# Causal attention with normalised queries and keys, then top-two expert FFN

A Trainium2 kernel in raw Bass, and a series of changes to it. Each change is traced through the code, then its result is given.

Each engine has its own program in one Block, and named semaphores carry every order between engines and DMAs. A first stage normalises x, writes it to DRAM and gathers router logits and norms. Attention then goes batch by batch: PE writes twelve units of scores into two PSUM slots, ACT takes Exp into prob, Pool masks parts of prob, and PE weighs the values in ten chunks that VectorE evacuates and divides. Meanwhile VectorE works out each token's two experts and its row indices, and Pool scatters rows into slot_x for the expert tiles. The expert results return through slot_y and are added to acc, which is stored to out.

## The inputs

The reference program's inputs, by name, type and shape:

~~~text
L0_attn_x: float32 [16, 512, 128]
L0_attn_Wq: float32 [128, 128]
L0_attn_Wk: float32 [128, 128]
L0_attn_Wv: float32 [128, 128]
L0_attn_Wo: float32 [128, 128]
L0_ffn_Wr: float32 [8, 128]
L0_ffn_W1: float32 [8, 512, 128]
L0_ffn_b1: float32 [8, 512]
L0_ffn_W2: float32 [8, 128, 512]
L0_ffn_b2: float32 [8, 128]
~~~

## The kernel

This version passes the check below. Parts that the changes do not touch are left out, as marked.

~~~python
from contextlib import ExitStack
import concourse.bass as bass
from concourse import mybir
P = 128
ALU = mybir.AluOpType
ACT = mybir.ActivationFunctionType
AX = mybir.AxisListType
F32 = mybir.dt.float32
F16 = mybir.dt.float16
I32 = mybir.dt.int32
U16 = mybir.dt.uint16
def build(nc, x, Wq, Wk, Wv, Wo, Wr, W1, b1, W2_, b2, out):
    NB, N, D = x.shape
    E, M, _ = W1.shape
    H, DH = 16, D // 16
    TB = N // P
    T = NB * TB
    QH, NQ = 4, H // 4
    MC = M // P
    HP = P // 2
    TOPK = 2
    FJ = 2
    FT = FJ * P
    FSH = FT.bit_length() - 1
    FFN_TILES = (TOPK * NB * N + E * (FT - 1)) // FT
    SLOTS = FFN_TILES * FT
    HALF = NB // 2
    EARLY = (TOPK * HALF * N - E * (FT - 1) + FT - 1) // FT
    COVER = (TOPK * HALF * N + E * (FT - 1)) // FT
    RETURN0 = COVER + 2
    BACK0 = RETURN0 + 4
    MOVES = TB * TOPK
    MORE = MOVES + 1
    SENT = MOVES + MORE * (HALF - 1)
    LEAD = 4
    SCALE, NORM_EPS, LN_EPS = 8.0, 1e-12, 1e-5
    UP = 64.0
    NQK = 2 * H
    WV0, WEND = E + 2 * D, E + 3 * D
    B1C, W2C, B2C = M, M + MC, 2 * M + MC
    WX = B2C + D
    ST = 4 * TB
    SELECT = 11
    UN, UW = 12, 3 * N
    KEPT = [0, 1, 2, 3, 4, 5, 6, 2, 3, 4, 5, 6]
    TILE_AT = (0, 3, 1, 2)
    CHUNK = E * FT // P
    FULL = {1: [(0, HP, HP, N - HP), (3, 0, N - HP, HP)], 2: [(1, P + HP, P + HP, N - P - HP), (2, 0, 2 * P + HP, P + HP)]}
    MASK_AT = {1: 0, 2: P}
    PIECES = ["p0 p1 0A12", "p2 p3 0B12", "0A13 0B10 0A11", "0B13 0B11 0A10", "0B21 0A22 0B22", "0A23 0B20 0B23",
              "0A21 0A20 1A12", "1B13 1B12 1B10", "1A11 1A10 1A13", "1B11 1A21 1A20", "1B21 1B22 1B20", "1A22 1B23 1A23"]
    WHERE = {piece: (u, j) for u, unit in enumerate(PIECES) for j, piece in enumerate(unit.split())}
    CHUNKS = ["0p", "0A1", "0B1", "0B2", "0A2", "1p", "1A1", "1B1", "1B2", "1A2"]
    CN = len(CHUNKS)
    def units_of(chunk):
        names = [f"p{g}" for g in range(QH)] if chunk[1] == "p" else [f"{chunk}{g}" for g in range(QH)]
        return [WHERE[name][0] for name in names]
    LAST_USE = [max(c for c in range(CN) if u in units_of(CHUNKS[c])) for u in range(UN)]
    MASKS = []
# ... lines 60 to 62 left out
    MASKED = [sum(len(m) for m in MASKS[:u + 1]) for u in range(UN)]
    MN = MASKED[-1]
    WV_PARTS = [(0, 0, QH), (QH * DH, 2 * QH, QH)]
# ... lines 66 to 68 left out
    def row_group(piece):
        return int(piece[3]) if piece[1] == "A" else int(piece[3]) ^ 2
    VW = 2 * DH + 2
    with ExitStack() as ctx:
        def sb(name, shape, dt=F32):
            return ctx.enter_context(nc.sbuf_tensor(name, shape, dt))
        def sem(name):
            return ctx.enter_context(nc.semaphore(name))
        def sems(names):
            return [sem(n) for n in names.split()]
        def pair(name):
            return [sem(f"{name}{s}") for s in range(2)]
        def dram(name, shape, dt=F32):
            return nc.dram_tensor(name, shape, dt).ap()
# ... lines 83 to 85 left out
        slot_y = dram("slot_y", [SLOTS, D])
        chunks = slot_x.rearrange("(c r) d -> c (r d)", r=CHUNK)
        identf = sb("identf", [P, P])
        identh = sb("identh", [P, P], F16)
        before = sb("before", [P, P], F16)
        ones = sb("ones", [P, P], F16)
        barred = sb("barred", [P, HP], F16)
        back = sb("back", [P, E])
        consti = sb("consti", [P, E + 1], I32)
        residue = sb("residue", [P, E], F16)
        wall = sb("wall", [P, WEND])
        wo = sb("wo", [P, D])
        wexp = sb("wexp", [P, E, WX])
# ... lines 99 to 177 left out
        psum = ctx.enter_context(nc.psum_tensor("psum", [P, 8, 512], F32))
# ... lines 179 to 182 left out
        ps_pick = psum[:, 7, 0:FFN_TILES]
        made = sem("made")
        w_in, wv_in, acc_in, b1_in, b2_in, wn_in = sems("w_in wv_in acc_in b1_in b2_in wn_in")
        rows_out = pair("rows_out")
        xs_in, cols_out = [pair("xs_in0"), pair("xs_in1")], [pair("cols_out0"), pair("cols_out1")]
        stats, mv_ready, std_ready, rstd_ready, xn_ready, split_done = sems("stats mv_ready std_ready rstd_ready xn_ready split_done")
        tr_done, xts_ready, joint_done, sq_ready, ss_ready = sems("tr_done xts_ready joint_done sq_ready ss_ready")
        norms_ready, halves, sel, selected = sems("norms_ready halves sel selected")
        blank_made, spared, pad_ready, padded = sems("blank_made spared pad_ready padded")
        wtr_done, wt_ready, btr_done, bt_ready = sems("wtr_done wt_ready btr_done bt_ready")
        r_step, counted, totals_read, placed = sems("r_step counted totals_read placed")
        routed = sem("routed")
        residue_ready, later_ready = sems("residue_ready later_ready")
        gap_exp, = sems("gap_exp")
        pick_ready, picked, plan_ready = sems("pick_ready picked plan_ready")
        xt_in, proj_done, rn_done, qn_done, proj_evac = sems("xt_in proj_done rn_done qn_done proj_evac")
        hi_done, dup_done = sems("hi_done dup_done")
        qk_turned = [sem(f"qk_turned{t}") for t in range(TB)]
        scored, exp_done, masked, lo_done = sems("scored exp_done masked lo_done")
        weighed, o_evac, wo_in, vp_made, vp_ready = sems("weighed o_evac wo_in vp_made vp_ready")
        rs_done, norm_done, ot_ready = sems("rs_done norm_done ot_ready")
        outp_done, added, idx_ready, combined, stored = sems("outp_done added idx_ready combined stored")
        rows_in, moved, xg_in, y_out = pair("rows_in"), pair("moved"), pair("xg_in"), pair("y_out")
        xgt_ready, w1_ready, w2_ready, hid_done = sems("xgt_ready w1_ready w2_ready hid_done")
        gelu_done, y_done, ys_ready = sems("gelu_done y_done ys_ready")
        block = ctx.enter_context(nc.Block())
        def some(count):
            return not isinstance(count, int) or count > 0
        def counted_by(eng, count):
            return count if isinstance(count, int) else eng.to_reg(count)
        def known(i, value):
            return isinstance(i, int) and i == value
        def at(i, n=1):
            return slice(i, i + n) if isinstance(i, int) else bass.ds(i, n)
        def tile_of(b, i):
            return i if known(b, 0) else TILE_AT[i]
        def batch_rows(t, b):
            return t.rearrange("b (t p) d -> p (b t) d", p=P)[:, at(TB * b, TB), :]
        def batch_cols(b):
            return xn_cols.rearrange("b d n -> d b n")[:, at(b), :].rearrange("d b n -> d (b n)")
        def tile_rows(t, k):
            return t.rearrange("(u p) d -> p u d", p=P)[:, at(FJ * k, FJ), :]
        def stage_a(eng, step):
# ... lines 226 to 230 left out
            for i in range(NB // 2 - 2, NB // 2):
                step(i, i % 2, i // 2)
        def attention(eng, body, between, each=False):
            for b in range(HALF if each else 3):
                body(b, b % 2)
# ... lines 236 to 257 left out
        def _(sp):
            def load_x(i, par):
                for s in range(2):
                    if some(2 * i + s - 3):
                        sp.wait_ge(xn_ready, 2 * i + s - 3)
                    sp.dma_start(xs[:, par, s], batch_rows(x, 2 * i + s)).then_inc(xs_in[par][s], 16)
# ... lines 264 to 283 left out
            load_x(0, 0)
            sp.dma_start(wall[:, 0:E], Wr.rearrange("e d -> d e"), allow_slow_non_contiguous=True).then_inc(w_in, 16)
            sp.dma_start(wall[:, E:E + D], Wq).then_inc(w_in, 16)
            sp.dma_start(wall[:, E + D:WV0], Wk).then_inc(w_in, 16)
# ... lines 288 to 291 left out
            stage_a(sp, step)
            def load_xt(b):
                if some(TB * b):
                    sp.wait_ge(proj_done, TB * b)
                sp.dma_start(xt[:], batch_cols(b)).then_inc(xt_in, 16)
# ... lines 297 to 310 left out
            for s in range(2):
                for par in range(2):
                    sp.wait_ge(cols_out[par][s], 16 * (NB // 4))
                sp.wait_ge(rows_out[s], 16 * (NB // 2))
            def load_rows(m, j):
                if some(8 * MOVES * (m - j)):
                    sp.wait_ge(moved[j], 8 * MOVES * (m - j))
                sp.dma_start(halves_of_rows[:, j, 0], batch_rows(xn_rows, m)).then_inc(rows_in[j], 16)
            def turn_qk(b, i, par):
                t = tile_of(b, i)
                tiles, units = counted_by(sp, TB * b + i + 1), counted_by(sp, UN * (b - 1))
                sp.wait_ge(made, 1)
                sp.wait_ge(dup_done, tiles)
                if some(b - 1):
                    sp.wait_ge(scored, units)
                sp.wait_ge(made, 1)
                to = qks[:, par].rearrange("p s q n -> p (s q) n")[:, :, t * P:(t + 1) * P]
                sp.dma_start_transpose(to, dup[:, t].rearrange("p s h c -> p (s h c)")).then_inc(qk_turned[t], 16)
            for t in range(TB):
                turn_qk(0, t, 0)
            sp.wait_ge(norms_ready, NB)
            load_rows(0, 0)
            load_rows(1, 1)
            load_xt(1)
            def load_acc(first, tiles):
                acc_rows = x.rearrange("b (t p) d -> p (b t) d", p=P)
                sp.dma_start(acc[:, first:first + tiles, :], acc_rows[:, first:first + tiles, :]).then_inc(acc_in, 16)
            load_acc(0, T // 2)
            def store_out(m):
                sp.wait_ge(added, m + 1)
                sp.dma_start(batch_rows(out, m), acc[:, at(TB * m, TB), :]).then_inc(stored, 16)
            rows_at = {(1, 1): 2, (2, 1): 3, (3, 1): 4, (4, 1): 5, (5, 0): 6, (5, 3): 7, (6, 3): 8, (7, 3): 9}
            def rows_due(b, t):
                if (b, t) in rows_at:
                    load_rows(rows_at[b, t], rows_at[b, t] % 2)
            def load_tile(k, s):
                if some(k - 1):
                    sp.wait_ge(xgt_ready, k - 1)
                sp.dma_start_transpose(xg[:, s], slot_x[FT * k:FT * (k + 1), :] if isinstance(k, int)
                                       else slot_x[bass.ds(FT * k, FT), :]).then_inc(xg_in[s], 16)
            def first_tiles():
                for j in range(2):
                    sp.wait_ge(moved[j], 8 * MOVES * HALF)
                for k in range(2):
                    load_tile(k, k)
            def body(b, par, second=False, last=False):
                if not last:
                    for t in range(TB):
                        if not second:
                            rows_due(b, t)
                        if t == TB - 1 and known(b, HALF - 1):
                            first_tiles()
                        turn_qk(b + 1, t, 1 - par)
                    if not (known(b, HALF - 1) or known(b, NB - 2)):
                        load_xt(b + 2)
                if not second:
                    rows_due(b, TB)
                else:
                    if not known(b, HALF):
                        count = counted_by(sp, MOVES * (b - 1))
                        sp.wait_ge(made, 1)
                        sp.wait_ge(combined, count)
                        store_out(b - HALF - 1)
                        store_out(b - 2)
            def store_tile(k, s):
                sp.wait_ge(ys_ready, k + 1)
                sp.dma_start(tile_rows(slot_y, k), ys[:, s]).then_inc(y_out[s], 16)
# ... lines 378 to 406 left out
            for h in range(2):
                sp.wait_ge(added, NB + h)
                first = TB * (NB - 1) + TB // 2 * h
                half = batch_rows(out, NB - 1)[:, TB // 2 * h:TB // 2 * (h + 1), :]
                sp.dma_start(half, acc[:, first:first + TB // 2, :]).then_inc(stored, 16)
            sp.wait_ge(stored, 16 * (NB + 1))
        @block.gpsimd
        def _(pool):
            pool.memset(identf[:], 1.0)
            pool.memset(identh[:], 1.0)
            pool.memset(before[:], 1.0)
            pool.memset(barred[:], 0.0)
            pool.memset(v[:], 0.0)
            pool.iota(consti[:, 0:E], pattern=[[-1, E]], base=E, channel_multiplier=0)
            pool.iota(consti[:, E:], pattern=[[1, 1]], base=0, channel_multiplier=FT)
            pool.iota(chunk_i[:], pattern=[[-P // E, E]], base=-P // E, channel_multiplier=1)
            pool.memset(my_expert[:], 1.0)
            pool.memset(upto[:], 0.0)
            pool.memset(weight[:], 1.0)
            pool.memset(ones[:], 1.0).then_inc(made, 1)
            pool.wait_ge(made, 1)
            for m in (identf, identh):
                pool.affine_select(out=m[:], in_=m[:], compare_op=ALU.is_equal, fill=0.0, base=0,
                                   pattern=[[-1, P]], channel_multiplier=1)
            pool.affine_select(out=before[:], in_=before[:], compare_op=ALU.is_gt, fill=0.0, base=0,
                               pattern=[[1, P]], channel_multiplier=-1)
            pool.affine_select(out=barred[:], in_=barred[:], compare_op=ALU.is_ge, fill=-60000.0, base=HP,
                               pattern=[[1, HP]], channel_multiplier=-1).then_inc(made, 1)
            pool.affine_select(out=my_expert[:], in_=my_expert[:], compare_op=ALU.is_ge, fill=0.0, base=0,
                               pattern=[[-P // E, E]], channel_multiplier=1).then_inc(blank_made, 1)
            pool.tensor_copy(my_chunk[:], chunk_i[:])
            pool.tensor_copy(back[:], consti[:, 0:E])
            pool.tensor_copy(tile_at[:], consti[:, E:])
            pool.memset(weight[:, E - 1:E], 1.0 - E)
            pool.memset(weight[:, 2 * E - 1:2 * E], 1.0 - E)
            pool.memset(weight[:, 3 * E - 1:3 * E], 0.0)
            pool.memset(v[:, :, :, DH:DH + 1], 1.0)
            pool.wait_ge(blank_made, 1)
            pool.affine_select(out=barred[0:HP, :], in_=barred[0:HP, :], compare_op=ALU.is_ge, fill=-60000.0, base=0,
                               pattern=[[1, HP]], channel_multiplier=-1)
            pool.affine_select(out=my_expert[:], in_=my_expert[:], compare_op=ALU.is_gt, fill=0.0, base=P // E,
                               pattern=[[P // E, E]], channel_multiplier=-1)
            pool.memset(cnt[:], 0.0).then_inc(made, 1)
            pool.memset(blank, 0.0).then_inc(blank_made, 1)
            pool.wait_ge(residue_ready, 2)
            pool.wait_ge(xn_ready, 2)
            for c in range(T * E // P):
                same = residue[:].rearrange("p (a e) -> p a e", a=1).broadcast_to([P, T, E])
                ins = pool.affine_select(out=later[:, c], in_=same, compare_op=ALU.is_gt, fill=0.0, base=-P * c,
                                         pattern=[[E, T], [1, E]], channel_multiplier=-1)
            ins.then_inc(later_ready, 1)
            def sum_squares(i, par):
# ... lines 459 to 461 left out
                for s in range(2):
# ... lines 463 to 475 left out
                    if some(b - 1):
                        pool.wait_ge(norms_ready, b - 1)
                    pool.tensor_tensor(sums[:, s], quarter_sums[:, :, :, 0], quarter_sums[:, :, :, 1], ALU.add)\
                        .then_inc(ss_ready, 1)
            def step(i, par, j):
                if not known(i, 0):
                    sum_squares(i - 1, 1 - par)
# ... lines 483 to 489 left out
            pool.wait_ge(vp_made, 1)
            pool.memset(vp[0:HP, :, :, DH:DH + 1], 1.0).then_inc(vp_made, 1)
            pool.wait_ge(vp_made, 2)
            pool.memset(vp[HP:P, :, :, VW - 1:VW], 1.0).then_inc(vp_made, 1)
            pool.wait_ge(vp_made, 3)
            def pad_last_tiles():
                pool.wait_ge(pad_ready, 1)
                pool.wait_ge(spared, 16)
                pool.indirect_dma_start(chunks, bass.IndirectOffsetOnAxis(ap=pad_at[:], axis=0), blank.bitcast(U16), None)\
                    .then_inc(padded, 16)
            def move(m, j, o, back, early=False):
                if o == 0:
                    before_it = 8 * MOVES * ((NB + m if back else m) - j)
# ... lines 503 to 522 left out
            def exps_done(count):
                count = counted_by(pool, count)
                pool.wait_ge(made, 1)
                pool.wait_ge(exp_done, count)
            def mask(b, k):
                for kind, first, n in MASKS[k]:
                    exps_done(UN * b + k + 1)
                    spot = MASK_AT[kind]
                    p = prob[:, KEPT[k], first * N:(first + n) * N]
                    p = p.rearrange("p (r c) -> p r c", r=n)[:, :, spot:spot + P]
                    pool.affine_select(out=p, in_=p, compare_op=ALU.is_ge, fill=0.0, base=HP,
                                       pattern=[[0, n], [0, 2], [1, HP]], channel_multiplier=-1).then_inc(masked, 1)
            SENDS = (0, 1, 3, 4, 5, 6, 8, 9, 11)
            BACKS = (0, 1, 3, 4, 6, 7, 9, 10)
            def send(b, k):
                if k in SENDS:
                    piece = MOVES + MORE * (b - 1) + SENDS.index(k)
                    move(piece // MOVES, piece // MOVES % 2, piece % MOVES, False)
            def body(b, par, second=False, last=False):
                if known(b, HALF):
                    for s in range(2):
                        pool.wait_ge(y_out[s], 16 * ((FFN_TILES + 1 - s) // 2))
                if known(b, 0):
                    pad_last_tiles()
                for k in range(UN):
                    mask(b, k)
                    if known(b, 0) and k == 5:
                        pool.wait_ge(routed, 1)
                        pool.wait_ge(padded, 16)
                    if not second and not known(b, 0):
                        send(b, k)
                        continue
                    order = [[BACKS.index(u)] if u in BACKS else [] for u in range(UN)]
                    if known(b, 0):
                        order = [[], [], [], [], [], [0], [1, 2], [3], [4, 5], [6], [7], []]
                    if last:
                        order = [[0, 1], [2, 3], [4, 5], [6, 7]] + [[]] * (UN - 4)
                    for o in order[k]:
                        move(b, par, o, second)
            def at_tile(k, phase):
                if phase == 0:
# ... lines 564 to 603 left out
        def _(act):
            def deviation(i):
                for s in range(2):
                    act.wait_ge(mv_ready, 2 * i + s + 1)
                    act.activation(std[:, s], mv[:, s, :, 1], ACT.Sqrt).then_inc(std_ready, 1)
# ... lines 609 to 622 left out
            def roots(i):
                for s in range(2):
                    act.wait_ge(ss_ready, 2 * i + s + 1)
                    act.activation(norms[:, at(TB * (2 * i + s), TB), :], sums[:, s], ACT.Sqrt, scale=1.0 / UP ** 2)\
                        .then_inc(norms_ready, 1)
            def step(i, par, j):
                for s in range(2):
# ... lines 630 to 652 left out
            for i in range(NB // 2 - 3, NB // 2):
                roots(i)
            def body(b, par, second=False, last=False):
                for k in range(UN):
                    act.wait_ge(scored, UN * b + k + 1)
                    sharing = [u for u in range(UN) if KEPT[u] == KEPT[k]]
                    if sharing[0] < k:
                        act.wait_ge(weighed, CN * b + LAST_USE[sharing[0]] + 1)
                    elif not known(b, 0):
                        act.wait_ge(weighed, CN * (b - 1) + LAST_USE[sharing[-1]] + 1)
                    act.activation(prob[:, KEPT[k], :], score[k % 2], ACT.Exp, scale=SCALE / UP ** 2)\
                        .then_inc(exp_done, 1)
            def gelus(k, s):
                for c in range(MC):
# ... lines 667 to 671 left out
                    act.activation(hs[:, s, c, :], psum[:, 2 * s + c // 2, (c % 2) * FT:(c % 2 + 1) * FT],
                                   ACT.Gelu, bias=ws[:, s, B1C + c:B1C + c + 1]).then_inc(gelu_done, 1)
            def between():
                act.wait_ge(selected, T // ST)
                act.activation(gapx[:, 0, :], gap[:], ACT.Exp).then_inc(gap_exp, 1)
                expert_tiles(act, gelus)
            attention(act, body, between)
        @block.tensor
        def _(pe):
            pe.wait_ge(made, 2)
            def joint(i, par):
                for s in range(2):
                    pe.wait_ge(xts_ready, 2 * i + s + 1)
                    for t in range(TB):
# ... lines 686 to 688 left out
                        pe.matmul(psum[:, 2 + t, 0:WV0], xts[:, par, s, t * P:(t + 1) * P], wall[:, 0:WV0],
                                  start=True, stop=True).then_inc(joint_done, 1)
            def step(i, par, j):
                for s in range(2):
# ... lines 693 to 712 left out
            def project(b, i):
# ... lines 714 to 716 left out
                if not known(b, 0):
                    if i == 0 and known(b, 1):
                        pe.wait_ge(routed, 1)
                    if i == 0 and some(b - 2):
                        pe.wait_ge(added, b - 2)
# ... lines 722 to 725 left out
            pairs = [v[:, i].rearrange("p (m j) x -> p m (j x)", j=2) for i in range(2)]
            def queries(ap, kt, first, cols):
                ap = ap[:, first:first + cols]
                return ap.rearrange("p (a c) -> p a c", c=HP)[:, ::-1, :] if kt == 2 else ap
            def scores(b, par, k):
                n = UN * b + k
                if k == 0:
                    for t in range(TB):
                        pe.wait_ge(qk_turned[t], 16 * (b + 1))
                if some(n - 1):
                    pe.wait_ge(exp_done, n - 1)
                s = score[k % 2]
                names = PIECES[k].split()
                if names[0][0] == "p":
                    bias = barred[:].rearrange("p (a c) -> p a c", a=1).broadcast_to([P, 2 * TB, HP])
                    for j in range(2):
                        pe.matmul(s[:, j * N:(j + 1) * N], identh[:], bias, start=True, stop=False, skip_group_check=True)
                    for c in range(2 * TB):
                        o, kt = c // TB, c % TB
                        low = slice(kt * P, kt * P + HP)
                        for side in range(2):
                            for j in range(2):
                                g = 32 * (int(names[j][1]) ^ 2 * side)
                                pe.matmul(s[HP * side:HP * (side + 1), j * N + c * HP:j * N + (c + 1) * HP],
                                          qks[g:g + 32, par, 1, 2 * o + side, low], qks[g:g + 32, par, 0, 2 * o + side, low],
                                          start=False, stop=True, skip_group_check=True)
                full = [(j, name) for j, name in enumerate(names) if name[0] != "p"]
                for i in range(2):
                    for j, name in sorted(full, key=lambda x: -int(x[1][2])):
                        kt, col, first, cols = FULL[int(name[2])][i]
                        g, slab = 32 * row_group(name), 2 * int(name[0]) + (name[1] == "B")
                        keys = qks[g:g + 32, par, 1, slab, kt * P:(kt + 1) * P]
                        mm = pe.matmul(s[:, j * N + col:j * N + col + cols], keys,
                                       queries(qks[g:g + 32, par, 0, slab], kt, first, cols), start=True, stop=True)
                mm.then_inc(scored, 1)
            def weigh(b, par, c):
                chunk = CHUNKS[c]
                o = int(chunk[0])
                if c == 0:
                    pe.wait_ge(proj_evac, TB * (b + 1))
                    if known(b, 0):
                        pe.wait_ge(routed, 1)
                if c in (0, 5) and some(2 * b + o):
                    pe.wait_ge(o_evac, 2 * b + o)
                if chunk[1] == "p":
                    pe.wait_ge(exp_done, UN * b + 2)
                    pe.wait_ge(vp_ready, b + 1)
                    for kt in range(TB):
                        for g in range(QH):
                            u, j = WHERE[f"p{g}"]
                            col = j * N + (TB * o + kt) * HP
                            mm = pe.matmul(ps_o[32 * g:32 * g + VW, kt * P:kt * P + HP],
                                           vp[:, par, kt * H // 2 + QH * o + g, :], prob[:, KEPT[u], col:col + HP],
                                           start=(kt == 0), stop=False,
                                           skip_group_check=True)
                else:
                    pe.wait_ge(masked, MN * b + MASKED[max(units_of(chunk))])
                    for i in range(2):
                        kt, col, first, cols = FULL[int(chunk[2])][i]
# ... lines 785 to 831 left out
            pe.wait_ge(proj_evac, TB)
            def body(b, par, second=False, last=False):
                if known(b, HALF):
                    pe.wait_ge(gelu_done, MC * FFN_TILES)
                    pe.wait_ge(ys_ready, FFN_TILES)
                fresh = known(b, 0) or known(b, HALF)
                for k in range(UN):
                    scores(b, par, k)
                    if k == 1 and not last and not known(b, 0):
                        project(b + 1, 0)
                    elif k == 2 and not fresh:
                        weigh(b - 1, 1 - par, 8)
                    elif k == 3:
                        if not fresh:
                            weigh(b - 1, 1 - par, 9)
                        if not last:
                            project(b + 1, 0 if known(b, 0) else 1)
                    elif k == 4:
                        weigh(b, par, 0)
                    elif k == 5:
                        if not last:
                            project(b + 1, 1 if known(b, 0) else 2)
                        weigh(b, par, 1)
                    elif k == 6:
                        weigh(b, par, 2)
                    elif k == 7:
                        if not last:
                            project(b + 1, 2 if known(b, 0) else 3)
                        weigh(b, par, 3)
                    elif k == 8 and known(b, 0):
                        project(b + 1, 3)
                    elif k == 8 and known(b, 1):
                        pe.wait_ge(pick_ready, 1)
                        pe.wait_ge(proj_evac, TB * (b + 2))
                        pe.matmul(ps_pick, pick[:], identh[:, 0:FFN_TILES], start=True, stop=True).then_inc(picked, 1)
                    elif k == 9:
                        weigh(b, par, 4)
                        if known(b, 1):
                            pe.wait_ge(wo_in, 16 * 4 * QH)
                            pe.wait_ge(plan_ready, 1)
                        if not known(b, 0):
                            out_project(b - 1, TB * (b + 1) if last else TB * (b + 2))
                    elif k == 10:
                        weigh(b, par, 5)
                        weigh(b, par, 6)
                    elif k == 11:
                        weigh(b, par, 7)
# ... lines 879 to 902 left out
                def step(k, s):
                    hidden(k, s)
                    if not known(k, 0):
                        outputs(k - 1, 1 - s)
# ... lines 907 to 919 left out
        def _(dve):
            back_t = back[:].rearrange("p (a e) -> p a e", a=1).broadcast_to([P, ST, E])
            def by_expert(ap):
                return ap.rearrange("p (t a) -> p t a", a=1).broadcast_to([P, ST, E])
            def select(h, c):
                tiles = at(ST * h, ST)
                src = spent[:] if c else logits[:, tiles, :]
                k = SELECT * h + 6 * c
                if c == 0:
                    count = counted_by(dve, ST * (h + 1))
                    dve.wait_ge(made, 1)
                    dve.wait_ge(sq_ready, count)
                    if some(h):
                        dve.wait_ge(selected, h)
                else:
                    dve.wait_ge(sel, k)
                dve.tensor_reduce(top[:, c], src, AX.X, ALU.max).then_inc(sel, 1)
                dve.wait_ge(sel, k + 1)
                dve.tensor_tensor(mark[:], src, by_expert(top[:, c]), ALU.is_equal).then_inc(sel, 1)
                dve.wait_ge(sel, k + 2)
                dve.tensor_tensor(mark[:], mark[:], back_t, ALU.mult).then_inc(sel, 1)
                dve.wait_ge(sel, k + 3)
                dve.tensor_reduce(rank[:, c], mark[:], AX.X, ALU.max).then_inc(sel, 1)
                dve.wait_ge(sel, k + 4)
                dve.tensor_tensor(hot[:, c, tiles, :], mark[:], by_expert(rank[:, c]), ALU.is_equal).then_inc(sel, 1)
                dve.wait_ge(sel, k + 5)
                if c == 0:
                    dve.scalar_tensor_tensor(out=spent[:], in0=hot[:, 0, tiles, :], scalar=-3.0e38, in1=src,
                                             op0=ALU.mult, op1=ALU.add).then_inc(sel, 1)
                else:
                    dve.tensor_tensor(both[:, tiles, :], hot[:, 0, tiles, :], hot[:, 1, tiles, :], ALU.add)
                    dve.tensor_tensor(gap[:, tiles], top[:, 1], top[:, 0], ALU.subtract).then_inc(selected, 1)
# ... lines 952 to 1006 left out
            def next_step():
                nonlocal steps
                steps += 1
                return steps
            def scale_of(b, to):
                if some(TB * b) and not (isinstance(b, int) and b > HALF):
                    dve.wait_ge(qn_done, TB * b)
                dve.tensor_scalar(to, norms[:, at(TB * b, TB), :], NORM_EPS / UP, None, ALU.max).then_inc(rn_done, 1)
                dve.wait_ge(rn_done, 2 * b + 1)
                dve.reciprocal(to, to).then_inc(rn_done, 1)
            def unload(b, par, i, late=False):
                tile, t = TB * b + i, tile_of(b, i)
                if i == 0:
                    dve.wait_ge(rn_done, 2 * NB if late else 2 * b + 2)
                dve.wait_ge(proj_done, tile + 1)
                if some(tile):
                    dve.wait_ge(lo_done, tile)
                bank = psum[:, t, :] if known(b, 0) else psum[:, 7, :]
                scale = norms[:, at(TB * b + t), :].rearrange("p t (h a) -> p (t h) a", a=1) if late else \
# ... lines 1026 to 1035 left out
            def halve(b, i):
# ... lines 1037 to 1043 left out
                dve.tensor_tensor(dup[:, t, :, :, 3 * DH:4 * DH], whole_qk, dup[:, t, :, :, 0:DH], ALU.subtract)\
                    .then_inc(lo_done, 1)
                dve.wait_ge(lo_done, tile + 1)
                q_to = dup[:, t, 0].rearrange("p h (c d) -> p h c d", d=DH)
                k_to = dup[:, t, 1].rearrange("p h (c d) -> p h c d", d=DH)
                dve.tensor_copy(q_to[:, :, 1:3, :], q_to[:, :, ::-3, :])
                dve.tensor_copy(k_to[:, :, 1:3, :], k_to[:, :, ::3, :]).then_inc(dup_done, 1)
            def prepare(b, par, i, late=False):
                unload(b, par, i, late)
                halve(b, i)
            def share_values(b, par):
                if known(b, 0):
                    dve.wait_ge(vp_made, 3)
                dve.wait_ge(proj_evac, TB * (b + 1))
                first = v[0:HP, par].rearrange("p (m j) x -> p j m x", j=2)[:, 0, :, 0:DH]
                dve.tensor_copy(vp[0:HP, par, :, 0:DH], first)
                other = v[0:HP, par].rearrange("p (m j) x -> p j m x", j=2)[:, 1, :, 0:DH]
                dve.tensor_copy(vp[HP:P, par, :, DH + 1:2 * DH + 1], other).then_inc(vp_ready, 1)
            select(T // ST - 2, 1)
            dve.wait_ge(norms_ready, 1)
            scale_of(0, rnb[:])
            for t in range(TB):
                prepare(0, 0, t)
            for c in range(TOPK):
                select(T // ST - 1, c)
            dve.wait_ge(btr_done, 1)
            dve.tensor_copy(wexp[:, :, B1C:W2C], psum[:, 5, 0:E * MC].rearrange("p (e c) -> p e c", e=E))\
                .then_inc(bt_ready, 1)
            dve.wait_ge(counted, 1)
            dve.tensor_copy(totals.rearrange("p c n -> p (c n)"), ps_o).then_inc(totals_read, 1)
            dve.wait_ge(counted, 2)
            def stepped(ins):
                ins.then_inc(r_step, 1)
                dve.wait_ge(r_step, next_step())
            stepped(dve.tensor_copy(counts[:], ps_o[:, 0:2 * E].rearrange("p (c e) -> p c e", c=2)))
            dve.tensor_copy(cnti[:, 0], counts[:, 0])
            stepped(dve.tensor_scalar(cnti[:, 1:3], counts[:], float(FT - 1), None, ALU.add))
# ... lines 1081 to 1107 left out
            dve.wait_ge(placed, 1)
            dve.wait_ge(norms_ready, NB)
            ranks = ps_pc.rearrange("p (h t e) -> p h t e", h=2, e=E)
            ahead = logits[:].rearrange("p (h t) e -> p h t e", h=2)
            at_rank = place.rearrange("p (h t) e -> p h t e", h=2)
            def of_halves(ap):
                return ap.rearrange("p h (a e) -> p h a e", a=1).broadcast_to([P, 2, T // 2, E])
# ... lines 1115 to 1118 left out
            for c in range(TOPK):
                dve.tensor_tensor(mine, hot[:, c], place, ALU.mult).then_inc(r_step, 1)
                dve.wait_ge(r_step, next_step())
                with nc.allow_low_precision(reason="one number that isn't zero, and whole"):
# ... lines 1123 to 1125 left out
            dve.wait_ge(r_step, next_step())
            dve.sem_inc(routed, 1)
            def pick_tiles():
                stepped(dve.tensor_scalar(past[:], ends[:].rearrange("p c e -> p (c e)"), tile_at[:], None, ALU.is_le))
                stepped(dve.tensor_tensor(past[:], past[:], weight[:], ALU.mult))
                stepped(dve.tensor_reduce(expert[:], past[:], AX.X, ALU.add))
                dve.tensor_scalar(pick[:], ones[:], expert[:], None, ALU.mult).then_inc(pick_ready, 1)
            def write_plan():
                dve.wait_ge(picked, 1)
                dve.tensor_copy(tile_i[:], ps_pick).then_inc(plan_ready, 1)
            by_block = by_token.rearrange("p (j r) -> p j r", r=32)
            of_heads = by_block[:, :, 0:VW].rearrange("p j (x y) -> p j x y", x=2)[:, :, :, 0:DH]
            to_heads = divided.rearrange("p (j h x y) -> p h j x y", h=2, x=2, y=DH)
            def evacuate(b, half):
                k = 2 * b + half
                dve.wait_ge(weighed, CN * b + CN // 2 * (half + 1))
                if some(k):
                    dve.wait_ge(norm_done, k)
                dve.transpose(by_token, ps_o).then_inc(o_evac, 1)
            def divide(b, half):
                k = 2 * b + half
                dve.wait_ge(o_evac, k + 1)
                dve.reciprocal(rs[:], by_block[:, :, DH:VW:DH + 1]).then_inc(rs_done, 1)
                dve.wait_ge(rs_done, k + 1)
                if some(b):
                    dve.wait_ge(ot_ready, b)
                dve.tensor_tensor(to_heads[:, half], of_heads,
                                  rs[:].rearrange("p j (x a) -> p j x a", a=1).broadcast_to([P, N // 32, 2, DH]),
                                  ALU.mult).then_inc(norm_done, 1)
            def turn_divided(b):
                dve.wait_ge(norm_done, 2 * b + 2)
                if some(b):
                    dve.wait_ge(outp_done, b)
                dve.transpose(ot, divided).then_inc(ot_ready, 1)
            def add_attention(b):
# ... lines 1161 to 1164 left out
                dve.tensor_tensor(a, ps_out.rearrange("p (t d) -> p t d", t=TB), a, ALU.add).then_inc(added, 1)
            def combine(m, j, part):
                for o in part:
                    c, t = o // TB, o % TB
                    if o == part[0]:
                        count = counted_by(dve, 8 * MOVES * (NB + m - j) + 16 * MOVES)
                        dve.wait_ge(made, 1)
                        dve.wait_ge(moved[j], count)
                    if c:
                        count = counted_by(dve, MOVES * m + o - TB + 1)
                        dve.wait_ge(made, 1)
                        dve.wait_ge(combined, count)
                    a = acc[:, at(TB * m + t), :]
                    r = rows[:, j, c, t:t + 1, :]
                    dve.scalar_tensor_tensor(out=a, in0=r, scalar=gate[:, c, at(TB * m + t)], in1=a,
                                             op0=ALU.mult, op1=ALU.add).then_inc(combined, 1)
            def body(b, par, second=False, last=False):
                fresh = known(b, 0) or known(b, HALF)
                if known(b, 0):
                    share_values(0, 0)
                if not (second or known(b, HALF)):
                    scale_of(b + 1, rnb[:])
                if not last:
                    prepare(b + 1, 1 - par, 0, second)
                if not fresh:
                    evacuate(b - 1, 1)
                if last:
                    divide(b - 1, 1)
                    turn_divided(b - 1)
                else:
                    prepare(b + 1, 1 - par, 1, second)
                    prepare(b + 1, 1 - par, 2, second)
                    if not fresh:
                        divide(b - 1, 1)
                        turn_divided(b - 1)
                    prepare(b + 1, 1 - par, 3, second)
                if known(b, 0):
                    pick_tiles()
                if known(b, 1):
                    write_plan()
                evacuate(b, 0)
                divide(b, 0)
                if not last:
                    share_values(b + 1, 1 - par)
                if not known(b, 0):
                    add_attention(b - 1)
                if second and not known(b, HALF):
                    added_before = counted_by(dve, b)
                    dve.wait_ge(made, 1)
                    dve.wait_ge(added, added_before)
                    combine(b - 1, 1 - par, range(MOVES))
                if last:
                    combine(b, par, range(2))
            def between():
# ... lines 1219 to 1248 left out
                def share_gates():
# ... lines 1250 to 1253 left out
                    dve.wait_ge(r_step, next_step())
                    dve.tensor_tensor(gate[:, 1], gate[:, 0], gapx[:, 0], ALU.mult).then_inc(r_step, 1)
                    dve.wait_ge(r_step, next_step())
                e = copy_w1(0, 0)
# ... lines 1258 to 1298 left out
            def finish(h):
# ... lines 1300 to 1310 left out
                shares = rs[:, blocks].rearrange("p j (x a) -> p j x a", a=1).broadcast_to([P, N // 64, 2, DH])
                dve.tensor_tensor(to_heads[:, 1, blocks], of_heads[:, blocks], shares, ALU.mult).then_inc(norm_done, 1)
                dve.wait_ge(norm_done, k + 1 + h)
                if h == 0:
# ... lines 1315 to 1329 left out
_INS = ["L0_attn_x", "L0_attn_Wq", "L0_attn_Wk", "L0_attn_Wv", "L0_attn_Wo", "L0_ffn_Wr", "L0_ffn_W1", "L0_ffn_b1",
        "L0_ffn_W2", "L0_ffn_b2"]
def kernel(**inputs):
# ... lines 1333 to 1337 left out
    for name in _INS:
        a = _np.ascontiguousarray(inputs[name])
        arrays[f"in_{name}"] = a
        args.append(nc.dram_tensor(f"in_{name}", a.shape, mybir.dt.from_np(a.dtype), kind="ExternalInput").ap())
    shape = arrays["in_L0_attn_x"].shape
    args.append(nc.dram_tensor("out_0", shape, F32, kind="ExternalOutput").ap())
# ... lines 1344 to 1347 left out
~~~

## The check

Each version is built for the chip and then run in the instruction-level simulator with its race detector on. The run must end, and the outputs must be finite and agree with the reference within bounds. A version can fail by a data race (a PSUM bank conflict among them), a semaphore race, a deadlock, NaN or inf, wrong values, a read of memory that it has not written, or a refusal by the build. The simulator fills memory that was never written with NaN and refuses most reads of bytes that still belong to an earlier tile.

## Change 1, to the kernel above

This one passes the check and is taken as given; a later change starts from it.

~~~diff
--- before.py
+++ after.py
@@ -198,7 +198,7 @@
         xt_in, proj_done, rn_done, qn_done, proj_evac = sems("xt_in proj_done rn_done qn_done proj_evac")
         hi_done, dup_done = sems("hi_done dup_done")
         qk_turned = [sem(f"qk_turned{t}") for t in range(TB)]
-        scored, exp_done, masked, lo_done = sems("scored exp_done masked lo_done")
+        scored, exp_done, masked, masked2, lo_done = sems("scored exp_done masked masked2 lo_done")
         weighed, o_evac, wo_in, vp_made, vp_ready = sems("weighed o_evac wo_in vp_made vp_ready")
         rs_done, norm_done, ot_ready = sems("rs_done norm_done ot_ready")
         outp_done, added, idx_ready, combined, stored = sems("outp_done added idx_ready combined stored")
~~~

## Change 2, to the kernel above

~~~diff
--- before.py
+++ after.py
@@ -191,7 +191,7 @@
         blank_made, spared, pad_ready, padded = sems("blank_made spared pad_ready padded")
         wtr_done, wt_ready, btr_done, bt_ready = sems("wtr_done wt_ready btr_done bt_ready")
         r_step, counted, totals_read, placed = sems("r_step counted totals_read placed")
-        routed = sem("routed")
+        routed, counts_read, ranks_read = sems("routed counts_read ranks_read")
         residue_ready, later_ready = sems("residue_ready later_ready")
         gap_exp, = sems("gap_exp")
         pick_ready, picked, plan_ready = sems("pick_ready picked plan_ready")
@@ -542,10 +542,10 @@
                 if known(b, HALF):
                     for s in range(2):
                         pool.wait_ge(y_out[s], 16 * ((FFN_TILES + 1 - s) // 2))
-                if known(b, 0):
-                    pad_last_tiles()
                 for k in range(UN):
                     mask(b, k)
+                    if known(b, 0) and k == 1:
+                        pad_last_tiles()
                     if known(b, 0) and k == 5:
                         pool.wait_ge(routed, 1)
                         pool.wait_ge(padded, 16)
~~~

The change creates the semaphores counts_read and ranks_read, and moves Pool's call of pad_last_tiles from before batch 0's unit loop to just after mask(b, 1). Two things are to be checked: whether the masks now ahead of pad_last_tiles wait only on exp_done counts that arrive without padded, and whether every move that scatters into slot_x still follows the wait on padded.

`exps_done(UN * b + k + 1)` asks exp_done for 1 and 2 in masks 0 and 1 of batch 0. ACT gives those after scored 1 and 2, with no wait on weighed, because KEPT 0 and 1 belong to one unit each and b is 0. PE issues both units at k == 0 and k == 1 after qk_turned. SP's `turn_qk(0, t, 0)` supplies that after dup_done, which VectorE raises in `prepare(0, 0, t)` ahead of its routing. Padded is no link of this chain. The kernel above waits on pad_ready and spared ahead of every mask, so neither of them needs a mask.

In batch 0's table the first filled entry is number 5, `[0]`, and the last is `[7]` at unit 10. At k == 5 `pool.wait_ge(padded, 16)` stands before `for o in order[k]`, and pad_last_tiles has been issued four units earlier. The Trainium skill's page DMA: Bandwidth & Descriptors says that the full 16 means all data landed. Later batches' moves follow on the same Pool queue, so every scatter comes after the padding.

Verdict: it passes the check.

Result: the version passed the check.

## Change 3, on top of change 1

~~~diff
--- before.py
+++ after.py
@@ -89,7 +89,7 @@
         identh = sb("identh", [P, P], F16)
         before = sb("before", [P, P], F16)
         ones = sb("ones", [P, P], F16)
-        barred = sb("barred", [P, HP], F16)
+        causal = sb("causal", [P, HP])
         back = sb("back", [P, E])
         consti = sb("consti", [P, E + 1], I32)
         residue = sb("residue", [P, E], F16)
@@ -415,7 +415,7 @@
             pool.memset(identf[:], 1.0)
             pool.memset(identh[:], 1.0)
             pool.memset(before[:], 1.0)
-            pool.memset(barred[:], 0.0)
+            pool.memset(causal[:], 1.0)
             pool.memset(v[:], 0.0)
             pool.iota(consti[:, 0:E], pattern=[[-1, E]], base=E, channel_multiplier=0)
             pool.iota(consti[:, E:], pattern=[[1, 1]], base=0, channel_multiplier=FT)
@@ -430,7 +430,7 @@
                                    pattern=[[-1, P]], channel_multiplier=1)
             pool.affine_select(out=before[:], in_=before[:], compare_op=ALU.is_gt, fill=0.0, base=0,
                                pattern=[[1, P]], channel_multiplier=-1)
-            pool.affine_select(out=barred[:], in_=barred[:], compare_op=ALU.is_ge, fill=-60000.0, base=HP,
+            pool.affine_select(out=causal[:], in_=causal[:], compare_op=ALU.is_ge, fill=0.0, base=HP,
                                pattern=[[1, HP]], channel_multiplier=-1).then_inc(made, 1)
             pool.affine_select(out=my_expert[:], in_=my_expert[:], compare_op=ALU.is_ge, fill=0.0, base=0,
                                pattern=[[-P // E, E]], channel_multiplier=1).then_inc(blank_made, 1)
@@ -442,7 +442,7 @@
             pool.memset(weight[:, 3 * E - 1:3 * E], 0.0)
             pool.memset(v[:, :, :, DH:DH + 1], 1.0)
             pool.wait_ge(blank_made, 1)
-            pool.affine_select(out=barred[0:HP, :], in_=barred[0:HP, :], compare_op=ALU.is_ge, fill=-60000.0, base=0,
+            pool.affine_select(out=causal[0:HP, :], in_=causal[0:HP, :], compare_op=ALU.is_ge, fill=0.0, base=0,
                                pattern=[[1, HP]], channel_multiplier=-1)
             pool.affine_select(out=my_expert[:], in_=my_expert[:], compare_op=ALU.is_gt, fill=0.0, base=P // E,
                                pattern=[[P // E, E]], channel_multiplier=-1)
@@ -737,9 +737,6 @@
                 s = score[k % 2]
                 names = PIECES[k].split()
                 if names[0][0] == "p":
-                    bias = barred[:].rearrange("p (a c) -> p a c", a=1).broadcast_to([P, 2 * TB, HP])
-                    for j in range(2):
-                        pe.matmul(s[:, j * N:(j + 1) * N], identh[:], bias, start=True, stop=False, skip_group_check=True)
                     for c in range(2 * TB):
                         o, kt = c // TB, c % TB
                         low = slice(kt * P, kt * P + HP)
@@ -748,7 +745,7 @@
                                 g = 32 * (int(names[j][1]) ^ 2 * side)
                                 pe.matmul(s[HP * side:HP * (side + 1), j * N + c * HP:j * N + (c + 1) * HP],
                                           qks[g:g + 32, par, 1, 2 * o + side, low], qks[g:g + 32, par, 0, 2 * o + side, low],
-                                          start=False, stop=True, skip_group_check=True)
+                                          start=True, stop=True)
                 full = [(j, name) for j, name in enumerate(names) if name[0] != "p"]
                 for i in range(2):
                     for j, name in sorted(full, key=lambda x: -int(x[1][2])):
@@ -768,7 +765,7 @@
                 if c in (0, 5) and some(2 * b + o):
                     pe.wait_ge(o_evac, 2 * b + o)
                 if chunk[1] == "p":
-                    pe.wait_ge(exp_done, UN * b + 2)
+                    pe.wait_ge(masked2, 2 * b + 2)
                     pe.wait_ge(vp_ready, b + 1)
                     for kt in range(TB):
                         for g in range(QH):
@@ -1133,6 +1130,11 @@
             def write_plan():
                 dve.wait_ge(picked, 1)
                 dve.tensor_copy(tile_i[:], ps_pick).then_inc(plan_ready, 1)
+            def mask_both(b, k):
+                dve.wait_ge(exp_done, UN * b + k + 1)
+                p = prob[:, KEPT[k], 0:2 * N].rearrange("p (a c) -> p a c", c=HP)
+                dve.tensor_tensor(p, p, causal[:].rearrange("p (a c) -> p a c", a=1).broadcast_to([P, 2 * N // HP, HP]),
+                                  ALU.mult).then_inc(masked2, 1)
             by_block = by_token.rearrange("p (j r) -> p j r", r=32)
             of_heads = by_block[:, :, 0:VW].rearrange("p j (x y) -> p j x y", x=2)[:, :, :, 0:DH]
             to_heads = divided.rearrange("p (j h x y) -> p h j x y", h=2, x=2, y=DH)
@@ -1186,8 +1188,10 @@
                     scale_of(b + 1, rnb[:])
                 if not last:
                     prepare(b + 1, 1 - par, 0, second)
+                mask_both(b, 0)
                 if not fresh:
                     evacuate(b - 1, 1)
+                mask_both(b, 1)
                 if last:
                     divide(b - 1, 1)
                     turn_divided(b - 1)
~~~

The change drops the barred bias matmuls, starts each diagonal score matmul afresh, and has VectorE multiply prob by causal in mask_both, which weigh awaits through masked2. Two things are to be checked: whether both of Pool's affine_select writes to causal are ordered before mask_both reads it, and whether VectorE reaches both mask_both calls without needing anything PE issues after its masked2 wait.

Pool issues both selects on causal ahead of every sum_squares. By the Trainium skill's page GPSIMD Engine Reference, a core starts an instruction after finishing its share of the one before, and an instruction completes when all eight cores are done. The increment of ss_ready therefore follows both writes. ACT's roots waits for ss_ready before raising norms_ready, and VectorE passes `dve.wait_ge(norms_ready, 1)` ahead of its body, so causal is finished when mask_both reads it.

PE's first `pe.wait_ge(masked2, 2 * b + 2)` is in `weigh(b, par, 0)`, at k == 4. VectorE's prepare needs `project(b + 1, 0)`, issued at k == 3 in batch 0 and at k == 1 later. The two mask_both calls need exp_done for units 0 and 1. Between them evacuate needs weighed at CN * b, whose chunks 8 and 9 go out at k == 2 and k == 3. All precede k == 4, so two increments per batch meet the wait.

Each diagonal block is one start=True matmul, and causal's zeros bar its later keys.

Verdict: it passes the check.

Result: the version passed the check.

## Change 4, to the kernel above

This one passes the check and is taken as given; a later change starts from it.

~~~diff
--- before.py
+++ after.py
@@ -316,6 +316,10 @@
                 if some(8 * MOVES * (m - j)):
                     sp.wait_ge(moved[j], 8 * MOVES * (m - j))
                 sp.dma_start(halves_of_rows[:, j, 0], batch_rows(xn_rows, m)).then_inc(rows_in[j], 16)
+            sp.wait_ge(norms_ready, NB)
+            load_rows(0, 0)
+            load_rows(1, 1)
+            load_xt(1)
             def turn_qk(b, i, par):
                 t = tile_of(b, i)
                 tiles, units = counted_by(sp, TB * b + i + 1), counted_by(sp, UN * (b - 1))
@@ -328,10 +332,6 @@
                 sp.dma_start_transpose(to, dup[:, t].rearrange("p s h c -> p (s h c)")).then_inc(qk_turned[t], 16)
             for t in range(TB):
                 turn_qk(0, t, 0)
-            sp.wait_ge(norms_ready, NB)
-            load_rows(0, 0)
-            load_rows(1, 1)
-            load_xt(1)
             def load_acc(first, tiles):
                 acc_rows = x.rearrange("b (t p) d -> p (b t) d", p=P)
                 sp.dma_start(acc[:, first:first + tiles, :], acc_rows[:, first:first + tiles, :]).then_inc(acc_in, 16)
@@ -546,7 +546,7 @@
                     pad_last_tiles()
                 for k in range(UN):
                     mask(b, k)
-                    if known(b, 0) and k == 5:
+                    if known(b, 0) and k == 4:
                         pool.wait_ge(routed, 1)
                         pool.wait_ge(padded, 16)
                     if not second and not known(b, 0):
@@ -554,7 +554,7 @@
                         continue
                     order = [[BACKS.index(u)] if u in BACKS else [] for u in range(UN)]
                     if known(b, 0):
-                        order = [[], [], [], [], [], [0], [1, 2], [3], [4, 5], [6], [7], []]
+                        order = [[], [], [], [], [0], [1], [2, 3], [4], [5], [6], [7], []]
                     if last:
                         order = [[0, 1], [2, 3], [4, 5], [6, 7]] + [[]] * (UN - 4)
                     for o in order[k]:
@@ -1062,8 +1062,8 @@
             select(T // ST - 2, 1)
             dve.wait_ge(norms_ready, 1)
             scale_of(0, rnb[:])
-            for t in range(TB):
-                prepare(0, 0, t)
+            prepare(0, 0, 0)
+            prepare(0, 0, 1)
             for c in range(TOPK):
                 select(T // ST - 1, c)
             dve.wait_ge(btr_done, 1)
@@ -1071,6 +1071,8 @@
                 .then_inc(bt_ready, 1)
             dve.wait_ge(counted, 1)
             dve.tensor_copy(totals.rearrange("p c n -> p (c n)"), ps_o).then_inc(totals_read, 1)
+            for t in range(2, TB):
+                prepare(0, 0, t)
             dve.wait_ge(counted, 2)
             def stepped(ins):
                 ins.then_inc(r_step, 1)
~~~

## Change 5, on top of change 4

~~~diff
--- before.py
+++ after.py
@@ -554,7 +554,7 @@
                         continue
                     order = [[BACKS.index(u)] if u in BACKS else [] for u in range(UN)]
                     if known(b, 0):
-                        order = [[], [], [], [], [0], [1], [2, 3], [4], [5], [6], [7], []]
+                        order = [[], [], [], [], [], [0], [1, 2], [3], [4, 5], [6], [7], []]
                     if last:
                         order = [[0, 1], [2, 3], [4, 5], [6, 7]] + [[]] * (UN - 4)
                     for o in order[k]:
~~~

The change restores batch 0's earlier table of moves, which begins at unit 5, and leaves Pool's waits on routed and padded at unit 4. Two things are to be checked: whether the table issues each of the eight moves once and after both waits, and whether routed and padded can arrive without any mask that Pool issues after unit 4.

The batch 0 table has UN = 12 entries: `[0]` at unit 5, `[1, 2]` at 6, `[3]` at 7, `[4, 5]` at 8, `[6]` at 9 and `[7]` at 10. MOVES is TB * TOPK = 8, so each move is issued once. The waits on routed and padded stand at k == 4, where the entry is empty, so all eight moves are behind both on Pool's queue. SP's `load_rows(2, 0)` wants moved at 8 * 8 * 2 = 128, but only in its body(1), and by unit 10 of batch 0 every move is out.

Pool calls pad_last_tiles before the unit loop, so the DMA that brings padded to 16 is issued ahead of mask 0. VectorE raises routed ahead of its body. PE meets routed at k == 3, in `project(1, 0)`, and first meets masked in `weigh(b, par, 1)` at k == 5; whatever PE gives towards routed is thus issued before it needs any mask. Both counts arrive without a mask after unit 4.

Verdict: it passes the check.

Result: the version passed the check.

## Change 6, on top of change 3

~~~diff
--- before.py
+++ after.py
@@ -745,7 +745,7 @@
                                 g = 32 * (int(names[j][1]) ^ 2 * side)
                                 pe.matmul(s[HP * side:HP * (side + 1), j * N + c * HP:j * N + (c + 1) * HP],
                                           qks[g:g + 32, par, 1, 2 * o + side, low], qks[g:g + 32, par, 0, 2 * o + side, low],
-                                          start=True, stop=True)
+                                          start=False, stop=True, skip_group_check=True)
                 full = [(j, name) for j, name in enumerate(names) if name[0] != "p"]
                 for i in range(2):
                     for j, name in sorted(full, key=lambda x: -int(x[1][2])):
~~~

The change gives the diagonal score matmuls start=False and skip_group_check=True in place of start=True, with no bias matmul ahead of them. Two things are to be checked: whether the has_written bits of the score columns are clear whenever these matmuls write them, in every batch, and whether the values that Exp then reads from score are this unit's products alone.

Unit k writes `score[k % 2]`, and UN is 12, so unit 0 of batch b reuses the slot that unit 10 of batch b - 1 wrote. That unit, "1B21 1B22 1B20", ends each N-column bank with `FULL[2][1]`: start=True over columns 0 to 191. The Trainium skill's page PSUM — Partial Sum Buffer says such a matmul clears the bank's has_written bits, then sets those of the columns it writes, and that ScalarE alters none. In banks j = 0 and 1 the bits of columns 0 to 191 are therefore set when unit 0 begins in batches 1 to HALF - 1, before the expert tiles use PSUM. Unit 1 finds the same after unit 11.

The diagonal matmuls for c = 0, 1 and 2 cover exactly columns 0 to 191. With start=False they add to the previous batch's scores there, while c = 3 to 7 overwrite. The wait on exp_done guards ACT's read but erases nothing, so in batches 1 to HALF - 1 Exp takes a sum of two units' products. mask_both multiplies by 0 or 1 and keeps the causal entries. Weigh uses them, and the attention outputs are wrong.

Verdict: it gives wrong values.

Result: the version gave wrong values.

~~~text
output 0 (16, 512, 128): relative error 1.829e-01 (under 2e-2 is asked for); farthest at (4, 9, 55): -2.8346776962280273 for -0.4301053285598755
~~~
